# A change to a kernel

A Trainium2 kernel in raw Bass. Each change is traced through the code before it is run; then its result is given, and at the end why.

## The inputs

The reference program's inputs, by name, type and shape:

~~~text
L0_attn_x: float32 [4, 1024, 256]
L0_attn_W_kvd: float32 [256, 64]
L0_attn_b_kvd: float32 [64]
L0_attn_W_ku: float32 [64, 2048]
L0_attn_b_ku: float32 [2048]
L0_attn_W_vu: float32 [64, 2048]
L0_attn_b_vu: float32 [2048]
L0_attn_W_kr: float32 [64, 1024]
L0_attn_b_kr: float32 [1024]
L0_attn_W_qd: float32 [256, 192]
L0_attn_b_qd: float32 [192]
L0_attn_W_qu: float32 [192, 2048]
L0_attn_b_qu: float32 [2048]
L0_attn_W_qr: float32 [192, 1024]
L0_attn_b_qr: float32 [1024]
L0_attn_W_o: float32 [2048, 256]
L0_attn_b_o: float32 [256]
L0_ffn_weight: float32 [256, 256]
L0_ffn_bias: float32 [256]
~~~

## The kernel

This version passes the check below. Parts that the changes do not touch are left out, as marked.

~~~python
from contextlib import ExitStack
import numpy as np
import concourse.bass as bass
from concourse import mybir
F32 = mybir.dt.float32
F32R = mybir.dt.float32r
BF16 = mybir.dt.bfloat16
FP16 = mybir.dt.float16
I32 = mybir.dt.int32
ACT = mybir.ActivationFunctionType
ALU = mybir.AluOpType
AX = mybir.AxisListType
ds = bass.ds
P = 128
NB, SEQ, HID = 4, 1024, 256
NH, HD, RD = 16, 128, 64
KVC, QC = 64, 192
NT = SEQ // P
HALF = SEQ // 2
PAIRS = NH // 2
SCALE = float(np.float32(1.0 / np.sqrt(HD + RD)))
# ... lines 22 to 27 left out
XN_MAX = float(np.sqrt(HID))
SPAN_STEPS = 5
LONG_SHORT = tuple((NT - 1 - n, n) for n in range(NT // 2))
# ... lines 31 to 34 left out
KEY_CHUNKS = {qt: [(c, min(HALF, (qt + 1) * P - c)) for c in range(0, (qt + 1) * P, HALF)] for qt in range(NT)}
KEY_CHUNKS[4] = [(0, 384), (384, 256)]
KEY_COLUMN = {qt: P if qt == 4 else 0 for qt in range(NT)}
# ... lines 38 to 42 left out
LN_TILES = NT // LN_PIECES
# ... lines 44 to 71 left out
LAST_SLOT = ITEM["score", LAST, SCORE_ITEMS - 1] % 2
def is_block(g):
    return 0 <= g < STEPS * BLOCKS
WA = 2 * 2 * P
WK = P
WP_COLS = 2 * WA + 2 * WK
WV_COLS = 2 * 2 * HID
WP_LOADS, WV_LOADS, PARTS_STORES = 3, 2, 4
B_QU, B_KU, B_VU, B_KR, B_QR, B_DOWN = 0, NH, 2 * NH, 3 * NH, 3 * NH + PAIRS, 3 * NH + 2 * PAIRS
COLUMNS = B_DOWN + 2
HEAD_COLUMNS = B_KR
LOAD_HEADS = 4
PARTS = 3
NORM_STEPS = 10
def query_column(part, h, rows):
    return rows * WA + (part * 2 + h) * P
def key_column(part):
    return 2 * WA + part * WK
def wq_part(parts, part):
    return parts[:, 0:2 * WA].rearrange("p (b q h c) -> p q h b c", b=2, q=2, h=2)[:, part]
def wk_part(parts, part):
    return parts[:, key_column(part):][:, 0:WK]
def build(nc, x, W_kvd, b_kvd, W_ku, b_ku, W_vu, b_vu, W_kr, b_kr, W_qd, b_qd, W_qu, b_qu, W_qr, b_qr,
          W_o, b_o, W_ffn, b_ffn, cos_t, sin_t, out):
    wp_dram = nc.dram_tensor("wp_scratch", (PAIRS, P * WA + 64 * (WP_COLS - WA)), F32R).ap()
    wv_dram = nc.dram_tensor("wv_scratch", (PAIRS, 64 * WV_COLS), F32R).ap()
    def wp_rows(p, all_rows):
        flat = wp_dram[ds(p, 1)]
        if all_rows:
            return flat[:, 0:P * WA].rearrange("a (p c) -> (a p) c", p=P).bitcast(F32)
        return flat[:, P * WA:].rearrange("a (p c) -> (a p) c", p=64).bitcast(F32)
    def wv_rows(p):
        return wv_dram[ds(p, 1)].rearrange("a (p q c) -> (a p) q c", p=64, q=2).bitcast(F32)
    def value_rows(values, rows):
        return values[rows, :, :, :].rearrange("p q h n -> p q (h n)").bitcast(F32)
    with ExitStack() as ctx:
        def sb(name, shape, dt=F32):
            return ctx.enter_context(nc.sbuf_tensor(name, shape, dt))
        def sem(name):
            return ctx.enter_context(nc.semaphore(name))
        ident_r, ident_bf, mask_bf = sb("ident", [P, P], F32R), sb("ident_bf", [P, P], BF16), sb("mask_bf", [P, P], BF16)
        ident = ident_r[:, :].bitcast(F32)
        cos, sin = sb("cos", [P, SEQ]), sb("sin", [P, SEQ])
        w_down, ffn_t, bias_out = sb("w_down", [P, 2, QC + KVC]), sb("ffn_t", [P, 2, HID]), sb("bias_out", [P, HID])
# ... lines 116 to 122 stand in the diff
        xn_t = sb("xn_t", [P, 2, SEQ])
        qa_hi, qa_lo = sb("qa_hi", [P, SEQ], F32R), sb("qa_lo", [P, SEQ], F32R)
        qb_kv_hi, qb_kv_lo = sb("qb_kv_hi", [P, SEQ], F32R), sb("qb_kv_lo", [P, SEQ], F32R)
        qb_stack = sb("qb_stack", [P, SEQ], F32R)
        kv_stack = sb("kv_stack", [P, SEQ], F32R)
        kv_nat = sb("kv_nat", [P, NT, 2 * KVC], F32R)
        c_t = [sb(f"c_t{i}", [P, NT, NH]) for i in range(2)]
        shift = sb("shift", [P, NT])
        xn_flat = xn[:, :, :].rearrange("p t n -> p (t n)")
        down_a, down_b = xn_flat[:, 0:SEQ], xn_flat[:, SEQ:2 * SEQ]
        nat_full = down_a[:, 0:NT * KVC].rearrange("p (t c) -> p t c", c=KVC)
        wp = sb("wp", [P, WP_COLS], F32R)
        wv = [sb(f"wv{s}", [P, 2, 2, HID], F32R) for s in range(2)]
        q_hi = [[sb(f"q_hi0{h}", [P, SEQ], F32R) for h in range(2)]]
        q_lo = [[sb(f"q_lo0{h}", [P, SEQ], F32R) for h in range(2)]]
        k_hi = [[sb(f"k_hi0{h}", [P, SEQ], F32R) for h in range(2)]]
        k_lo = [[sb(f"k_lo0{h}", [P, SEQ], F32R) for h in range(2)]]
        swapped, k_rope, q_x, q_y = (sb(n, [P, SEQ]) for n in ("swapped", "k_rope", "q_x", "q_y"))
        row_min, row_sum, row_inv = sb("row_min", [P, 8]), sb("row_sum", [P, 4, 2, 2]), sb("row_inv", [P, 4, 2, 2])
        with ExitStack() as early:
# ... lines 143 to 149 stand in the diff
            first_swapped = ffn_rows[:, :, :, :].rearrange("p a b c -> p (a b c)")
            brow, brow_rest = sb_early("brow", [HEAD_COLUMNS, P]), sb_early("brow_rest", [COLUMNS - HEAD_COLUMNS, P])
            ones, bprod = sb_early("ones", [P, P]), sb_early("bprod", [P, NH])
            qr, kr = sb_early("qr", [P, 2, NH * RD]), sb_early("kr", [P, NH * RD])
            wp_parts = [sb_early(f"wp_parts{i}", [P, WP_COLS], F32R) for i in range(PARTS)]
            wv_parts = [sb_early(f"wv_parts{i}", [P, 2, 2, HID], F32R) for i in range(PARTS)]
        with ExitStack() as plain:
            probs = [plain.enter_context(nc.sbuf_tensor(f"probs{i}", [P, 2, (NT + 1) * P], F32)) for i in range(2)]
        with ExitStack() as short:
            probs_s = [short.enter_context(nc.sbuf_tensor(f"probs_s{i}", [P, 2, 2 * (NT + 1) * P], FP16)) for i in range(2)]
        probs_r = [sb(f"probs_r{i}", [P, 2, (NT + 1) * P], F32R) for i in range(2)]
        probs_hi = sb("probs_hi", [P, TURNED, 512], F32R)
        kv_short = [sb(f"kv_short{i}", [P, NT, KVC], FP16) for i in range(2)]
        u_hi, u_pair = sb("u_hi", [P, 4 * P], F32R), sb("u_pair", [P, 4 * P], F32R)
        acc = sb("acc", [P, NT, HID])
        q_hi.append([sb(f"q_hi1{h}", [P, SEQ], F32R) for h in range(2)])
        q_lo.append([sb(f"q_lo1{h}", [P, SEQ], F32R) for h in range(2)])
        k_hi.append([sb(f"k_hi1{h}", [P, SEQ], F32R) for h in range(2)])
        k_lo.append([sb(f"k_lo1{h}", [P, SEQ], F32R) for h in range(2)])
        ring = [ctx.enter_context(nc.psum_tensor(f"ring{i}", [P, SEQ], F32)) for i in range(2)]
        turn = [ctx.enter_context(nc.psum_tensor(f"turn{i}", [P, 512], F32)) for i in range(2)]
# ... lines 171 to 177 stand in the diff
        wo_loaded = [sem(f"wo_loaded{c}") for c in range(NH // LOAD_HEADS)]
        rope_w_loaded, ffn_loaded, b_rows_loaded, trig_loaded = sem("rope_w_loaded"), sem("ffn_loaded"), sem("b_rows_loaded"), sem("trig_loaded")
        cols_full, cols_ready = sem("cols_full"), sem("cols_ready")
        sizes_ready, span_full, span_step = sem("sizes_ready"), sem("span_full"), sem("span_step")
        norm_step, norm_log, norm_inverse, xn0_ready = sem("norm_step"), sem("norm_log"), sem("norm_inverse"), sem("xn0_ready")
        head_turned, turned_w_ready, fold_full, fold_hi, fold_lo = (
            sem(n) for n in ("head_turned", "turned_w_ready", "fold_full", "fold_hi", "fold_lo"))
        rope_scaled, rope_w_ready = sem("rope_scaled"), sem("rope_w_ready")
        parts_stored = [sem(f"parts_stored{i}") for i in range(1 + PARTS)]
        ffn_step, bias_step, bias_left = sem("ffn_step"), sem("bias_step"), sem("bias_left")
        ring_full = sem("ring_full")
        x_loaded = sem("x_loaded")
        stored = [sem(f"stored{n}") for n in range(BLOCKS)]
        stats_ready, combine_step, log_ready, inverse_ready, refine_step = (
            sem(n) for n in ("stats_ready", "combine_step", "log_ready", "inverse_ready", "refine_step"))
        xn_ready, residual_ready = sem("xn_ready"), sem("residual_ready")
        xnt_ready, down_ready, down_hi, down_lo = sem("xnt_ready"), sem("down_ready"), sem("down_hi"), sem("down_lo")
        linear_ready, c_ready = sem("linear_ready"), sem("c_ready")
        nat_left, nat_hi, nat_ready, short_ready = sem("nat_left"), sem("nat_hi"), sem("nat_ready"), sem("short_ready")
        keys_stacked, queries_stacked = sem("keys_stacked"), sem("queries_stacked")
        first_swap = [sem(f"first_swap{h}") for h in range(2)]
        keys_spread = [sem(f"keys_spread{s}") for s in range(2)]
        wp_loaded, wv_loaded = sem("wp_loaded"), sem("wv_loaded")
        evacuated = sem("evacuated")
        keys_swapped, x_swapped, y_swapped = sem("keys_swapped"), sem("x_swapped"), sem("y_swapped")
        rope_step, hi_step, k_lo_ready = sem("rope_step"), sem("hi_step"), sem("k_lo_ready")
        min_ready = sem("min_ready")
        exp_ready = sem("exp_ready")
        turn_full, turned_hi, turned_ready = sem("turn_full"), sem("turned_hi"), sem("turned_ready")
        u_full, u_hi_ready, u_ready, u_copied = sem("u_full"), sem("u_hi_ready"), sem("u_ready"), sem("u_copied")
        o_full, inv_ready, acc_half, acc_ready = sem("o_full"), sem("inv_ready"), sem("acc_half"), sem("acc_ready")
        block = ctx.enter_context(nc.Block())
        SPREAD_DMAS = 4
        SWAP_DMAS = 4
        ROWS_DMAS, REST_DMAS, ROPE_W_DMAS, STACK_DMAS = 3, 7, 5, 2
        TURN_DMAS = 4
        LOADS = NH // LOAD_HEADS
        cols_ps = o_ps[:, :, :].rearrange("p a b -> p (a b)")
        sizes, span_ps = swapped[:, 0:3 * 2 * KVC].rearrange("p (c d k) -> p c d k", c=3, d=2), cols_ps[:, COLUMNS:COLUMNS + 1]
        fold_ps = (u_ps[:, :], o_ps[:, :, :].rearrange("p a b -> p (a b)"))
        QA, QB, VU, KU = (slice(i * P, (i + 1) * P) for i in range(4))
        KU_BKU = slice(3 * P + 64, 4 * P + 1)
        def parts_of(p):
            return (wp, wv[0]) if p == 0 else (wp_parts[(p - 1) % PARTS], wv_parts[(p - 1) % PARTS])
        def down_part(k):
# ... lines 223 to 227 left out
        def half_tiles(k):
            return slice(k * NT // 2, (k + 1) * NT // 2)
        def natural_columns(slot):
            return ring[slot][:, 0:NT // 2 * P].rearrange("p (t c) -> p t c", c=P)
# ... lines 232 to 251 left out
        def in_heads(columns):
            return columns.rearrange("p (h n) -> p h n", h=2)
# ... lines 254 to 296 left out
        def _(sp):
            def swap_rows(rows, source, signal):
                for a, b in ((rows, rows + 32), (rows + 32, rows)):
                    sp.dma_start(swapped[a:a + 32, :], source[b:b + 32, :]).then_inc(signal, 16)
# ... lines 301 to 323 left out
            def load_wv(m):
# ... lines 325 to 328 left out
                highs = wv_rows(m % PAIRS)[:, 0:1, :].to_broadcast([64, 2, 2 * HID])
                sp.dma_start(value_rows(wv[m % 2], slice(0, 64)), highs).then_inc(wv_loaded, 16)
                sp.dma_start(value_rows(wv[m % 2], slice(64, P)), wv_rows(m % PAIRS)).then_inc(wv_loaded, 16)
            def load_x(b):
                sp.wait_ge(acc_ready, ((b - 1) * PAIRS + 1) * BLOCKS * 2)
                sp.dma_start(x_sb[:, :, :], x[ds(b, 1)].rearrange("a (t p) d -> p (a t) d", p=P)).then_inc(x_loaded, 16)
            def first_swaps():
                sp.wait_ge(ffn_step, 6)
                sp.wait_ge(bias_step, NH + 1)
                for h, (rows, source) in enumerate(((64, q_x), (0, q_y))):
                    sp.wait_ge(evacuated, QUERY_X + h + 1)
                    for a, b in ((rows, rows + 32), (rows + 32, rows)):
                        sp.dma_start(first_swapped[a:a + 32, :], source[b:b + 32, :]).then_inc(first_swap[h], 16)
            def stack(b):
                sp.wait_ge(down_lo, b * 2 + 1)
                for to, source, signal in ((kv_stack, slice(64, P), keys_stacked), (qb_stack, slice(0, 64), queries_stacked)):
                    for rows, part in ((slice(0, 64), qb_kv_hi), (slice(64, P), qb_kv_lo)):
                        sp.dma_start(to[rows, :].bitcast(F32), part[source, :].bitcast(F32)).then_inc(signal, 16)
# ... lines 347 to 383 left out
            def load_heads(turn):
                if turn >= 2:
                    sp.wait_ge(head_turned, (turn - 1) * LOAD_HEADS)
                heads, i = slice(turn * LOAD_HEADS * HD, (turn + 1) * LOAD_HEADS * HD), turn % 2
                for to, source in ((qu_a[i][:, :], W_qu[0:P, heads]), (qb_vu[i][0:64, :], W_qu[P:QC, heads]),
                                   (qb_vu[i][64:P, :], W_vu[:, heads]), (ku[i][0:64, :], W_ku[:, heads])):
                    sp.dma_start(to, source).then_inc(turn_loaded[turn], 16)
            x_tiles = x[0].rearrange("(t p) d -> p t d", p=P)
            sp.dma_start(x_sb[:, 0:NT // 2, :], x_tiles[:, 0:NT // 2, :]).then_inc(x0_loaded[0], 16)
            sp.dma_start(x_sb[:, NT // 2:NT, :], x_tiles[:, NT // 2:NT, :]).then_inc(x0_loaded[1], 16)
# ... lines 394 to 411 left out
        def _(pool):
            def residual(b):
# ... lines 414 to 418 left out
                for t in range(NT):
                    pool.tensor_tensor(x_sb[:, t, :], x_sb[:, t, :], bias_out[:, :], ALU.add).then_inc(residual_ready, 1)
            def combine(b):
# ... lines 422 to 430 left out
                pool.tensor_scalar(squares, squares, 1.0 / HID, EPS, ALU.mult, ALU.add).then_inc(combine_step, 1)
# ... lines 432 to 458 left out
            def step(m):
# ... lines 460 to 470 left out
                    pool.wait_ge(rope_step, (m + 1) * ROPE_OPS + 8)
                    down_low(b + 1, 0)
                    down_low(b + 1, 1)
                rope(pool, m + 1, range(8, 9))
                low_keys(pool, m + 1, 0)
                rope(pool, m + 1, range(9, 10))
                if more and pair == 5:
                    pool.wait_ge(rope_step, (m + 1) * ROPE_OPS + ROPE_OPS)
                    residual(b + 1)
                    pool.wait_ge(residual_ready, (b + 2) * NT)
                if more and pair == 7:
                    short_keys(b + 1)
            def rope_columns(p):
                if p > PARTS:
                    wait_stored(pool, p - PARTS)
                to = parts_of(p)[0]
                done = p * 2
                for part in range(2):
                    for h in range(2):
                        other = slice(64 - 64 * h, P - 64 * h)
                        head = slice((p * 2 + h) * RD, (p * 2 + h + 1) * RD)
                        q_to, k_to = wq_part(to, part)[:, h, :, other], wk_part(to, part)[:, other]
                        if part == 0:
                            pool.tensor_copy(q_to, qr[:, :, head])
                            last = pool.tensor_copy(k_to, kr[:, head])
                        else:
                            pool.tensor_tensor(q_to, qr[:, :, head], wq_part(to, 0)[:, h, :, other].bitcast(F32), ALU.subtract)
                            last = pool.tensor_tensor(k_to, kr[:, head], wk_part(to, 0)[:, other].bitcast(F32), ALU.subtract)
                    last.then_inc(rope_w_ready, 1)
                    pool.wait_ge(rope_w_ready, done + part + 1)
            def load_wo(c):
                pool.dma_start(wo[:, c * LOAD_HEADS:(c + 1) * LOAD_HEADS, :],
                               W_o[c * LOAD_HEADS * P:(c + 1) * LOAD_HEADS * P, :].rearrange("(h p) n -> p h n", p=P)).then_inc(wo_loaded[c], 16)
            def load_rope_w(to, source):
                pool.dma_start(to, source).then_inc(rope_w_loaded, 16)
            def store_parts(p):
                pool.wait_ge(fold_lo, p * 2 + 2)
                parts, values = parts_of(p)
                stored_p = parts_stored[0 if p == 0 else 1 + (p - 1) % PARTS]
                pool.dma_start(wp_rows(p, True), parts[:, 0:WA].bitcast(F32)).then_inc(stored_p, 16)
                pool.dma_start(wp_rows(p, False), parts[0:64, WA:WP_COLS].bitcast(F32)).then_inc(stored_p, 16)
                for part, rows in enumerate((slice(0, 64), slice(64, P))):
                    pool.dma_start(wv_rows(p)[:, part, :], value_rows(values, rows)[:, part, :]).then_inc(stored_p, 16)
            pool.memset(ident[:, :], 0.0).then_inc(ident_made, 1)
            pool.wait_ge(ident_made, 1)
# ... lines 516 to 521 stand in the diff
            pool.wait_ge(ident_made, 5)
            pool.affine_select(out=mask_bf[:, :], in_=mask_bf[:, :], compare_op=ALU.is_ge, fill=MASKED, base=0,
                               pattern=[[-1, P]], channel_multiplier=1).then_inc(ident_made, 1)
            pool.tensor_copy(ident_bf[:, :], ident[:, :]).then_inc(ident_made, 1)
            pool.tensor_copy(nat_wc[:, 0:KVC], ident[:, P - KVC:P]).then_inc(ident_made, 1)
            pool.wait_ge(turn_loaded[0], 16 * TURN_DMAS)
            load_rope_w(qr[:, 0, :], W_qr[0:P, :])
            for rows in (slice(0, 64), slice(64, P)):
                load_rope_w(qr[rows, 1, :], W_qr[P:QC, :])
                load_rope_w(kr[rows, :], W_kr)
            load_wo(1)
            pool.dma_start(ffn, W_ffn.rearrange("(c p) n -> p c n", p=P)).then_inc(ffn_loaded, 16)
            for i, bias in enumerate((b_o, b_ffn)):
                pool.dma_start(b_rows[:, i, :], bias.partition_broadcast(P)).then_inc(b_rows_loaded, 16)
            load_wo(2)
            pool.dma_start(cos[:, :], cos_t).then_inc(trig_loaded, 16)
            pool.dma_start(sin[:, :], sin_t).then_inc(trig_loaded, 16)
            load_wo(3)
            pool.wait_ge(ident_made, 8)
            pool.wait_ge(rope_w_loaded, 16 * ROPE_W_DMAS)
            for rows in range(2):
                last = pool.tensor_scalar(qr[:, rows, :], qr[:, rows, :], -SCALE, None, ALU.mult)
            last.then_inc(rope_scaled, 1)
            pool.wait_ge(rope_scaled, 1)
            for p in range(PAIRS):
                rope_columns(p)
                store_parts(p)
            residual(0)
            pool.wait_ge(residual_ready, NT)
            short_keys(0)
            for m in range(STEPS):
                step(m)
        @block.scalar
        def _(act):
            def leave(what, b, k):
                entry = (what, b, k)
                act.wait_ge(ring_full, ITEM[entry] + 1)
                full = ring[slot_of(entry)][:, :]
                if what == "transpose":
                    act.activation(xn_t[:, k, :], full, ACT.Identity).then_inc(xnt_ready, 1)
                elif what == "down":
                    to, _, _, part = down_part(k)
                    act.activation(to, full, ACT.Identity, bias=b_down[:, part:part + 1]).then_inc(down_ready, 1)
                elif what == "natural":
                    act.wait_ge(c_ready, b * 2 + k + 1)
# ... lines 567 to 585 left out
            def next_apply(b, piece):
                if b < NB:
                    act.wait_ge(refine_step, b * REFINE_STEPS)
                    for t in range(piece * LN_TILES, (piece + 1) * LN_TILES):
                        last = act.activation(xn[:, t, :], x_sb[:, t, :], ACT.Identity, scale=rstd[:, t:t + 1], bias=shift[:, t:t + 1])
# ... lines 591 to 639 left out
            def turned_high(g, i):
# ... lines 641 to 644 left out
                act.activation(probs_hi[:, r % TURNED, 0:width], turn[r % 2][:, 0:width], ACT.Identity, scale=RAISE).then_inc(turned_hi, 1)
# ... lines 646 to 738 left out
            def head_turned_high(i):
# ... lines 740 to 743 left out
                act.activation(turned[i % 2][:, QA], turn[i % 2][:, QA], ACT.Identity)
                once = turn[i % 2][:, P:P + 3 * 64].rearrange("p (a c) -> p a c", c=64).unsqueeze(2).to_broadcast([P, 3, 2, 64])
                act.activation(turned[i % 2][:, P:4 * P].rearrange("p (a b c) -> p a b c", a=3, b=2), once, ACT.Identity).then_inc(turned_w_ready, 1)
            def folded_high(i):
                p, h = divmod(i, 2)
                act.wait_ge(fold_full, i + 1)
                if i == 0:
                    act.wait_ge(ident_made, 8)
# ... lines 752 to 771 left out
            def first_apply():
                act.wait_ge(norm_step, NORM_STEPS)
                for t in range(NT // 2, NT):
                    last = act.activation(xn[:, t, :], x_sb[:, t, :], ACT.Identity, scale=rstd[:, t:t + 1], bias=shift[:, t:t + 1])
                last.then_inc(xn0_ready, 1)
            def load_row(to, source, loaded):
                act.dma_start(to, source).then_inc(loaded, 16)
# ... lines 779 to 854 left out
        def _(dve):
            def leave(what, b, k):
                entry = (what, b, k)
                if what == "natural":
                    dve.wait_ge(ring_full, ITEM[entry] + 1)
                    dve.tensor_tensor(c_t[b % 2][:, half_tiles(k), :], natural_columns(slot_of(entry))[:, :, KVC:KVC + NH],
                                      c0[:, :].unsqueeze(1).to_broadcast([P, NT // 2, NH]), ALU.add).then_inc(c_ready, 1)
                elif what == "linear":
                    if b > 0:
                        dve.wait_ge(residual_ready, b * NT + NT)
                    dve.wait_ge(ring_full, ITEM[entry] + 1)
                    some = half_tiles(k)
                    dve.tensor_tensor(x_sb[:, some, :], ring[slot_of(entry)][:, :].rearrange("p (t n) -> p t n", n=HID), x_sb[:, some, :],
# ... lines 868 to 876 left out
            def next_statistics(b, piece):
                if b < NB:
                    if piece == 0:
                        dve.wait_ge(x_loaded, b * 16)
                    for t in range(piece * LN_TILES, (piece + 1) * LN_TILES):
                        last = dve.bn_stats(stats[:, t, :], x_sb[:, t, :])
# ... lines 883 to 899 left out
            def turned_low(g, i):
# ... lines 901 to 905 left out
                dve.scalar_tensor_tensor(out=probs_low(g, w, first_kt, tiles), in0=turn[r % 2][:, 0:width], scalar=RAISE,
# ... lines 907 to 918 left out
            def accumulate(g, w, h):
# ... lines 920 to 924 left out
                if h == 0:
                    if pair == 0:
                        start = x_sb
                        if (n, w) == (0, 0):
                            dve.wait_ge(linear_ready, b * 2 + 2)
                            dve.wait_ge(residual_ready, b * NT + NT)
# ... lines 931 to 1031 left out
            def key_sizes():
                bits = sizes.bitcast(I32)
                for d in range(2):
                    last = dve.tensor_scalar(sizes[:, 2, d, :], ident[:, P - KVC:P], b_down[:, 1:2], None, ALU.mult)
# ... lines 1036 to 1041 left out
            def key_spans():
# ... lines 1043 to 1052 left out
                dve.tensor_scalar(nat_wc[64:P, 0:KVC], ident[64:P, P - KVC:P], spans[64:P, 2:3], None, ALU.mult).then_inc(span_step, 1)
            def first_statistics():
                for t in range(NT):
                    if t % (NT // 2) == 0:
                        dve.wait_ge(x0_loaded[t // (NT // 2)], 16)
                    last = dve.bn_stats(stats[:, t, :], x_sb[:, t, :])
                last.then_inc(norm_step, 1)
            def first_moments():
# ... lines 1061 to 1068 left out
                dve.tensor_scalar(squares, squares, 1.0 / HID, EPS, ALU.mult, ALU.add).then_inc(norm_step, 1)
# ... lines 1070 to 1084 left out
            def first_rows():
                dve.wait_ge(norm_step, NORM_STEPS)
                for t in range(NT // 2):
                    last = dve.tensor_scalar(xn[:, t, :], x_sb[:, t, :], rstd[:, t:t + 1], shift[:, t:t + 1], ALU.mult, ALU.add)
                last.then_inc(xn0_ready, 1)
            def folded_low(i):
                p, h = divmod(i, 2)
                to = slice(64 * h, 64 * h + 64)
                f, (parts, values) = fold_ps[i % 2], parts_of(p)
                chunks = f[:, 0:130].rearrange("p (b c) -> p b c", b=2)
                dve.wait_ge(fold_hi, i + 1)
                dve.scalar_tensor_tensor(out=wq_part(parts, 1)[:, h, :, to], in0=chunks[:, :, 0:64], scalar=-SCALE,
                                         in1=wq_part(parts, 0)[:, h, :, to].bitcast(F32), op0=ALU.mult, op1=ALU.subtract)
                dve.scalar_tensor_tensor(out=values[64:P, 1, h, :], in0=f[64:P, 256:512], scalar=spans[64:P, 1:2],
                                         in1=values[64:P, 0, h, :].bitcast(F32), op0=ALU.mult, op1=ALU.subtract).then_inc(fold_lo, 1)
            def binary_ffn():
                dve.wait_ge(ffn_loaded, 16)
                dve.tensor_reduce(alpha[:, :], ffn[:, :, :], AX.X, ALU.add, apply_absolute_value=True).then_inc(ffn_step, 1)
                dve.tensor_scalar(ffn_bin[:, :, :], ffn[:, :, :], 0.0, 2.0, ALU.is_ge, ALU.mult).then_inc(ffn_step, 1)
                dve.wait_ge(ffn_step, 2)
                dve.tensor_scalar(alpha[:, :], alpha[:, :], 1.0 / HID, None, ALU.mult).then_inc(ffn_step, 1)
                dve.wait_ge(ffn_step, 3)
                for o in range(2):
                    last = dve.tensor_scalar(ffn_bin[:, o, :], ffn_bin[:, o, :], 1.0, alpha[:, o:o + 1], ALU.subtract, ALU.mult)
                last.then_inc(ffn_step, 1)
                dve.wait_ge(ffn_step, 4)
                dve.tensor_tensor(ffn_bin[:, :, :], ffn_bin[:, :, :], ffn[:, :, :], ALU.subtract).then_inc(ffn_step, 1)
                dve.wait_ge(ffn_step, 5)
                dve.tensor_tensor(ffn_bin[:, :, :], ffn_bin[:, :, :], ffn[:, :, :], ALU.add).then_inc(ffn_step, 1)
            def value_bias(load):
                dve.wait_ge(wo_loaded[load], 16)
                dve.wait_ge(cols_ready, 1)
                for h in range(load * LOAD_HEADS, (load + 1) * LOAD_HEADS):
                    bias = cols[:, B_VU + h:B_VU + h + 1]
                    if h == 0:
                        dve.tensor_scalar(bias_acc[:, :], wo[:, h, :], bias, None, ALU.mult).then_inc(bias_step, 1)
                    else:
                        dve.wait_ge(bias_step, h)
                        dve.scalar_tensor_tensor(out=bias_acc[:, :], in0=wo[:, h, :], scalar=bias, in1=bias_acc[:, :], op0=ALU.mult,
                                                 op1=ALU.add).then_inc(bias_step, 1)
            def output_bias():
                dve.wait_ge(b_rows_loaded, 32)
                dve.tensor_tensor(bias_out[:, :], b_rows[:, 0, :], b_rows[:, 1, :], ALU.add).then_inc(bias_step, 1)
            def bias_leave():
                entry = ("bias", 0, 0)
                full = ring[slot_of(entry)]
                dve.wait_ge(bias_step, NH + 1)
                dve.wait_ge(ring_full, ITEM[entry] + 1)
                dve.tensor_tensor(bias_out[:, :], full[:, 0:HID], bias_out[:, :], ALU.add)
                dve.tensor_scalar(c0[:, :], full[:, HID:HID + NH], SCALE, None, ALU.mult)
                dve.tensor_copy(ffn_t[:, :, :].rearrange("p a c -> p (a c)"), full[:, HALF:SEQ]).then_inc(bias_left, 1)
            first_statistics()
            head_columns()
            first_moments()
            first_refine()
            dve.wait_ge(ident_made, 8)
            value_bias(0)
            bias_columns()
            key_sizes()
            first_rows()
            key_spans()
            folded_low(0)
            folded_low(1)
            value_bias(1)
            folded_low(2)
            first_down_low(0)
            folded_low(3)
            value_bias(2)
            folded_low(4)
            first_down_low(1)
            folded_low(5)
            binary_ffn()
            folded_low(6)
            value_bias(3)
            output_bias()
            folded_low(7)
            rope(dve, 0, range(0, 1))
            folded_low(8)
            rope(dve, 0, range(1, 2))
            folded_low(9)
            rope(dve, 0, range(2, 3))
            bias_leave()
            rope(dve, 0, range(3, 5))
            rope(dve, 0, range(5, 6))
            folded_low(10)
            folded_low(11)
            low_keys(dve, 0, 1)
            low_keys(dve, 0, 0)
            folded_low(12)
            leave("linear", 0, 0)
            folded_low(13)
            rope(dve, 0, range(6, 8))
            folded_low(14)
            folded_low(15)
            leave("linear", 0, 1)
            rope(dve, 0, range(8, 9))
            leave("natural", 0, 0)
            rope(dve, 0, range(9, ROPE_OPS))
# ... lines 1183 to 1186 left out
            turned_low(LAST, 0)
            turned_low(LAST, 1)
            u_low(LAST - 1)
            turned_low(LAST, 2)
            accumulate(LAST - 1, 0, 0)
            invert_sums(LAST)
            accumulate(LAST - 1, 0, 1)
            turned_low(LAST, 3)
            turned_low(LAST, 4)
            accumulate(LAST - 1, 1, 0)
            accumulate(LAST - 1, 1, 1)
            u_low(LAST)
            accumulate(LAST, 0, 0)
            accumulate(LAST, 0, 1)
            accumulate(LAST, 1, 0)
            accumulate(LAST, 1, 1)
        @block.tensor
        def _(pe):
            def slot_left(entry):
                if ITEM[entry] < 2:
                    return
                what, owner, k = ENTRIES[ITEM[entry] - 2]
                if what == "score":
                    pe.wait_ge(min_ready, owner * SCORE_ITEMS + k + 1)
                elif what == "project":
                    pe.wait_ge(evacuated, owner * PROJ_ITEMS + k + 1)
                elif what == "transpose":
                    pe.wait_ge(xnt_ready, owner * 2 + k + 1)
                elif what == "down":
                    pe.wait_ge(down_ready, owner * 2 + k + 1)
                elif what == "linear":
                    pe.wait_ge(linear_ready, owner * 2 + k + 1)
                elif what == "bias":
                    pe.wait_ge(bias_left, 1)
                else:
                    pe.wait_ge(nat_left, owner * 2 + k + 1)
            def begin(what, b, k):
                if b == NB:
                    return
                entry = (what, b, k)
                slot_left(entry)
                to = ring[slot_of(entry)]
                if what == "transpose":
                    if k == 0 and b == 0:
                        pe.wait_ge(xn0_ready, 2)
# ... lines 1232 to 1238 stand in the diff
                    if b == 0 and k == 0:
                        pe.wait_ge(down_loaded, 32)
                    part = down_part(k)[3]
                    for half in range(2):
                        tokens = slice(half * HALF, (half + 1) * HALF)
                        for kc in range(2):
                            mm = pe.matmul(to[:, tokens], w_down[:, kc, part * P:(part + 1) * P], xn_t[:, kc, tokens],
                                           start=(kc == 0), stop=(kc == 1))
                elif what == "linear":
                    for t in range(NT // 2):
                        tokens = slice((k * NT // 2 + t) * P, (k * NT // 2 + t + 1) * P)
                        for kc in range(2):
                            mm = pe.matmul(to[:, t * HID:(t + 1) * HID], xn_t[:, kc, tokens], ffn_t[:, kc, :],
                                           start=(kc == 0), stop=(kc == 1))
                else:
                    if k == 0:
                        pe.wait_ge(down_ready, b * 2 + 2)
                    if b == 0 and k == 0:
                        pe.wait_ge(fold_lo, NH)
                    for t in range(NT // 2):
                        tokens = slice((k * NT // 2 + t) * P, (k * NT // 2 + t + 1) * P)
                        pe.matmul(to[:, t * P:t * P + KVC + NH], down_b[:, tokens], nat_wc[:, :], start=True, stop=False)
                        mm = pe.matmul(to[:, t * P + KVC:t * P + KVC + NH], down_a[:, tokens], wc_a[:, :], start=False, stop=True)
                mm.then_inc(ring_full, 1)
            def first_linear(k, tiles):
                entry = ("linear", 0, k)
                if 0 in tiles:
                    slot_left(entry)
                    pe.wait_ge(bias_left, 1)
                for t in tiles:
                    tokens = slice((k * NT // 2 + t) * P, (k * NT // 2 + t + 1) * P)
                    for kc in range(2):
                        mm = pe.matmul(ring[slot_of(entry)][:, t * HID:(t + 1) * HID], xn_t[:, kc, tokens], ffn_t[:, kc, :],
                                       start=(kc == 0), stop=(kc == 1))
                if NT // 2 - 1 in tiles:
                    mm.then_inc(ring_full, 1)
            def project_pair(m, k):
                entry = ("project", m, k)
                slot_left(entry)
                to = ring[slot_of(entry)]
                if m % PAIRS == 0 and k == QUERY_X:
                    pe.wait_ge(queries_stacked, (m // PAIRS + 1) * (16 * STACK_DMAS))
                    pe.wait_ge(down_lo, (m // PAIRS + 1) * 2)
                if k == 0:
                    if m % PAIRS == 0:
# ... lines 1284 to 1289 left out
                for c in range(2):
# ... lines 1291 to 1299 left out
                    for n, (w, moving) in enumerate(passes):
                        mm = pe.matmul(to[:, tokens], w, moving[:, tokens], start=(n == 0), stop=(n == len(passes) - 1))
                mm.then_inc(ring_full, 1)
# ... lines 1303 to 1312 left out
            def scores(g, x, c):
# ... lines 1314 to 1326 left out
                mm = pe.matmul(to, ql, kh[:, keys], start=False, stop=True, skip_group_check=masked)
                if masked:
                    mm.then_inc(ring_full, 1)
            def turn_group(g, i, *masked):
# ... lines 1331 to 1340 left out
                for t in range(tiles):
                    for h in range(2):
# ... lines 1343 to 1346 left out
                        mm = pe.transpose(turn_r[r % 2][:, (2 * t + h) * P:(2 * t + h + 1) * P],
                                          probs_turned(g, w, h, kt), ident_r[:, :])
                mm.then_inc(turn_full, 1)
# ... lines 1350 to 1365 left out
            def weigh_low(g):
# ... lines 1367 to 1372 left out
                for w, qt in enumerate(LONG_SHORT[g % BLOCKS]):
                    for kt in range(0, qt + 1, 2):
                        ends = w == 1 and kt + 2 > qt
                        for half in range(2):
                            to = u_bank(g)[half * 64:(half + 1) * 64, w * 2 * P:(w + 1) * 2 * P]
                            if kt < qt:
                                mm = pe.matmul(to, values[:, kt + half, :], probs_low(g, w, kt + half, 1), start=False, stop=ends,
                                               tile_position=(0, half * 64), skip_group_check=True)
                            else:
                                mm = pe.matmul(to[:, half * P:(half + 1) * P], values[:, kt, :],
                                               probs_low(g, w, kt, 1)[:, half * P:(half + 1) * P], start=False, stop=ends,
                                               tile_position=(0, half * 64), skip_group_check=True)
                            if ends:
                                mm.then_inc(u_full, 1)
            def output(g, w):
# ... lines 1388 to 1401 left out
                for h in range(2):
                    head = slice((w * 2 + h) * P, (w * 2 + h + 1) * P)
                    pe.matmul(o_bank(g, w)[:, h, :], u_hi[:, head], wv[slot][:, 0, h, :], start=True, stop=False)
                    mm = pe.matmul(o_bank(g, w)[:, h, :], u_pair[:, head], wv[slot][:, 1, h, :], start=False, stop=True)
                mm.then_inc(o_full, 1)
# ... lines 1407 to 1490 left out
                    mask(g, 2)
                    scores(g, 2, 0)
                    turn_group(g - 1, 3)
                    output(g - 2, 0)
                    scores(g, 2, 1)
                    weigh_high(g - 1, 1)
                    turn_group(g - 1, 4)
                    mask(g, 3)
                    scores(g, 3, 0)
                    if pair == 6:
                        begin("linear", b + 1, 0)
                    weigh_high(g - 1, 2)
                    weigh_high(g - 1, 3)
                    if pair == 7:
                        begin("natural", b + 1, 0)
                    weigh_high(g - 1, 4)
                    output(g - 2, 1)
                    turn_group(g, 0)
                    weigh_low(g - 1)
                    if pair == 5:
                        begin("transpose", b + 1, 0)
                    turn_group(g, 1)
                    mask(g + 1, 0)
                else:
                    scores(g, 0, 0)
                    scores(g, 0, 1)
                    turn_group(g - 1, 2, (g, 1))
                    scores(g, 1, 0)
                    weigh_high(g - 1, 0)
                    if pair == 7:
                        begin("natural", b + 1, 1)
                    mask(g, 2)
                    scores(g, 2, 0)
                    scores(g, 2, 1)
                    if pair == 5:
                        begin("transpose", b + 1, 1)
                    if pair == 6:
                        begin("linear", b + 1, 1)
                    weigh_high(g - 1, 1)
                    turn_group(g - 1, 3)
                    mask(g, 3)
                    output(g - 2, 0)
                    turn_group(g - 1, 4)
                    scores(g, 3, 0)
# ... lines 1535 to 1548 stand in the diff
                if i % LOAD_HEADS == 0:
                    pe.wait_ge(wo_loaded[i // LOAD_HEADS], 16)
                if i >= 2:
                    pe.wait_ge(fold_lo, i - 1)
                elif i == 1:
                    pe.wait_ge(span_step, 1)
                w, f = turned[i % 2], fold_ps[i % 2]
                pe.matmul(f[:, 0:65], w[:, QA], w[:, KU_BKU], start=True, stop=True)
                pe.matmul(f[:, 65:130], w[:, QB], w[:, KU_BKU], start=True, stop=True)
                pe.matmul(f[:, 130:131], w[:, KU], cols[:, B_QU + i:B_QU + i + 1], start=True, stop=True)
                pe.matmul(f[:, 256:512], w[:, VU], wo[:, i, :], start=True, stop=True).then_inc(fold_full, 1)
            def biases():
                entry = ("bias", 0, 0)
                to = ring[slot_of(entry)]
                slot_left(entry)
                pe.wait_ge(ident_made, 8)
                pe.wait_ge(bias_step, NH)
                pe.wait_ge(bprod_ready, 1)
                pe.matmul(to[:, 0:HID], ones[:, :], bias_acc[:, :], start=True, stop=True)
                pe.matmul(to[:, HID:HID + NH], ones[:, :], bprod[:, :], start=True, stop=True)
                pe.wait_ge(ffn_step, 6)
                for o in range(2):
                    for k in range(2):
                        mm = pe.transpose(to[:, HALF + k * HID + o * P:HALF + k * HID + (o + 1) * P], ffn_bin[:, o, k * P:(k + 1) * P], ident[:, :])
                mm.then_inc(ring_full, 1)
            def head_columns():
                pe.wait_ge(rows_loaded, 16 * ROWS_DMAS)
                pe.transpose(cols_ps[:, 0:HEAD_COLUMNS], brow[:, :], ident[0:HEAD_COLUMNS, 0:HEAD_COLUMNS]).then_inc(cols_full, 1)
            def rest_columns():
                rest = COLUMNS - HEAD_COLUMNS
                pe.wait_ge(rest_loaded, 16 * REST_DMAS)
                pe.wait_ge(cols_ready, 1)
                pe.transpose(cols_ps[:, HEAD_COLUMNS:COLUMNS], brow_rest[:, :], ident[0:rest, 0:rest]).then_inc(cols_full, 1)
            def key_bounds():
                pe.wait_ge(ident_made, 8)
                pe.wait_ge(sizes_ready, 2)
                for c in range(3):
                    mm = pe.matmul(span_ps, sizes[:, c, :, :].rearrange("p d k -> p (d k)"), ones[:, 0:1], start=(c == 0), stop=(c == 2))
                mm.then_inc(span_full, 1)
            pe.wait_ge(ident_made, 2)
            head_columns()
            turn_head(0)
            turn_head(1)
            rest_columns()
            turn_head(2)
# ... lines 1594 to 1668 left out
def kernel(**inputs):
# ... lines 1670 to 1679 left out
    out = nc.dram_tensor("out_0", (NB, SEQ, HID), F32, kind="ExternalOutput").ap()
# ... lines 1681 to 1683 left out
~~~

## The check

Each version is built for the chip and then run in the instruction-level simulator with its race detector on. The run must end, and the outputs must be finite and agree with the reference within bounds. A version can fail by a data race, a semaphore race, a deadlock, NaN or inf, wrong values, a read of memory that it has not written, or a refusal by the build. The simulator fills memory that was never written with NaN and refuses most reads of bytes that still belong to an earlier tile. The race detector takes semaphore waits and drains, with what follows from them, as order. Queue order serves between TensorE's matmuls and transposes, except in the row-tile case below; on another engine it does not order a compute instruction's write after an earlier compute instruction's read, whatever the distance. It also counts as data races, when nothing orders them, two engines on one PSUM bank and 32-partition quadrant, reads included; two matmuls from different row tiles of one tiling mode into one bank and quadrant; and two Pool instructions in which different Q7 cores both read or both write the same 16 partitions, the cores being counted from each operand's start partition. A wait on an engine's compute instruction covers its earlier compute instructions. Most reads of SBUF or PSUM bytes last written under another tensor's name are refused, padding included.

## Change 1, to the kernel above

~~~diff
--- before.py
+++ after.py
@@ -116,7 +116,10 @@
         cols = sb("cols", [P, COLUMNS])
         bias_p, wc_a, c0, nat_wc = sb("bias_p", [P, PAIRS, 3]), sb("wc_a", [P, NH]), sb("c0", [P, NH]), sb("nat_wc", [P, KVC + NH])
         spans = sb("spans", [P, 4])
-        x_sb, xn = sb("x_sb", [P, NT, HID]), sb("xn", [P, NT, HID])
+        x_sb = sb("x_sb", [P, NT, HID])
+        with ExitStack() as plain_rows:
+            xn = plain_rows.enter_context(nc.sbuf_tensor("xn", [P, NT, HID], F32))
+        xn_r = sb("xn_r", [P, NT, HID], F32R)
         stats, moments = sb("stats", [P, NT, 6]), sb("moments", [P, 3, NT])
         var_eps, log, rstd, newton = (sb(n, [P, NT]) for n in ("var_eps", "log", "rstd", "newton"))
         b_down = cols[:, B_DOWN:B_DOWN + 2]
@@ -143,7 +146,10 @@
             def sb_early(name, shape, dt=F32):
                 return early.enter_context(nc.sbuf_tensor(name, shape, dt))
             wo = sb_early("wo", [P, NH, HID])
-            qu_a, qb_vu, ku = ([sb_early(f"{n}{i}", [P, LOAD_HEADS * HD]) for i in range(2)] for n in ("qu_a", "qb_vu", "ku"))
+            with ExitStack() as plain_heads:
+                qu_a, qb_vu, ku = ([plain_heads.enter_context(nc.sbuf_tensor(f"{n}{i}", [P, LOAD_HEADS * HD], F32)) for i in range(2)]
+                                   for n in ("qu_a", "qb_vu", "ku"))
+            qu_a_r, qb_vu_r, ku_r = ([sb_early(f"{n}_r{i}", [P, LOAD_HEADS * HD], F32R) for i in range(2)] for n in ("qu_a", "qb_vu", "ku"))
             turned = [sb_early(f"turned{i}", [P, 4 * P + 1]) for i in range(2)]
             ffn_rows, ffn_bin, alpha = sb_early("ffn_rows", [P, 2, 2, HID]), ffn_t, sb_early("alpha", [P, 2])
             ffn, b_rows, bias_acc = ffn_rows[:, 0, :, :], ffn_rows[:, 1, :, :], sb_early("bias_acc", [P, HID])
@@ -171,7 +177,7 @@
         turn_r = [bank[:, :].bitcast(F32R) for bank in turn]
         u_ps = ctx.enter_context(nc.psum_tensor("u_ps", [P, 512], F32))
         o_ps = ctx.enter_context(nc.psum_tensor("o_ps", [P, 2, HID], F32))
-        ident_made = sem("ident_made")
+        ident_made, halves_cleared = sem("ident_made"), sem("halves_cleared")
         x0_loaded = [sem(f"x0_loaded{i}") for i in range(2)]
         rows_loaded, rest_loaded, bprod_ready = sem("rows_loaded"), sem("rest_loaded"), sem("bprod_ready")
         down_loaded, turn_loaded = sem("down_loaded"), [sem(f"turn_loaded{i}") for i in range(NH // LOAD_HEADS)]
@@ -516,6 +522,8 @@
             pool.affine_select(out=ident_r[:, :], in_=ident_r[:, :], compare_op=ALU.not_equal, fill=1.0, base=0,
                                pattern=[[-1, P]], channel_multiplier=1).then_inc(ident_made, 1)
             load_wo(0)
+            for tile in ku:
+                pool.memset(tile[64:P, :], 0.0).then_inc(halves_cleared, 1)
             pool.memset(mask_bf[:, :], 0.0).then_inc(ident_made, 1)
             pool.memset(ones[:, :], 1.0).then_inc(ident_made, 1)
             pool.memset(nat_wc[:, :], 0.0).then_inc(ident_made, 1)
@@ -1232,7 +1240,7 @@
                     elif k == 0:
                         pe.wait_ge(xn_ready, b * LN_PIECES)
                     for t in range(NT):
-                        mm = pe.transpose(to[:, t * P:(t + 1) * P], xn[:, t, k * P:(k + 1) * P], ident[:, :])
+                        mm = pe.transpose(to[:, t * P:(t + 1) * P].bitcast(F32R), xn_r[:, t, k * P:(k + 1) * P], ident_r[:, :])
                 elif what == "down":
                     if k == 0:
                         pe.wait_ge(xnt_ready, b * 2 + 2)
@@ -1535,14 +1543,16 @@
             def turn_head(i):
                 load, source = i // LOAD_HEADS, i // LOAD_HEADS % 2
                 columns = slice(i % LOAD_HEADS * HD, (i % LOAD_HEADS + 1) * HD)
-                to = turn[i % 2]
+                to = turn_r[i % 2]
+                if i == 0:
+                    pe.wait_ge(halves_cleared, 2)
                 if i % LOAD_HEADS == 0:
                     pe.wait_ge(turn_loaded[load], 16 * TURN_DMAS)
                 if i >= 2:
                     pe.wait_ge(turned_w_ready, i - 1)
-                pe.transpose(to[:, QA], qu_a[source][:, columns], ident[:, :])
-                pe.transpose(to[:, P:2 * P], qb_vu[source][:, columns], ident[:, :])
-                mm = pe.transpose(to[:, 2 * P:2 * P + 64], ku[source][0:64, columns], ident[0:64, 0:64])
+                pe.transpose(to[:, QA], qu_a_r[source][:, columns], ident_r[:, :])
+                pe.transpose(to[:, P:2 * P], qb_vu_r[source][:, columns], ident_r[:, :])
+                mm = pe.transpose(to[:, 2 * P:3 * P], ku_r[source][:, columns], ident_r[:, :])
                 mm.then_inc(head_turned, 1)
             def fold(i):
                 pe.wait_ge(turned_w_ready, i + 1)
~~~

### Trace

1. The hunks in order.
- Hunk 1: `xn` (F32, [128, 8, 256]) is allocated in a scope that closes at once; `xn_r` (F32R, same shape) is allocated directly after it.
- Hunk 2: `qu_a`, `qb_vu`, `ku` (two each, [128, 512] F32) move into the closed scope `plain_heads`; `qu_a_r`, `qb_vu_r`, `ku_r` (F32R) follow through `sb_early`.
- Hunk 3: new semaphore `halves_cleared`.
- Hunk 4: Pool memsets `ku[0][64:128]` and `ku[1][64:128]` to 0, each adding 1 to `halves_cleared`.
- Hunk 5: the "transpose" item reads `xn_r` and `ident_r` and writes an F32R view of `ring`.
- Hunk 6: `turn_head` writes `turn_r`, waits for `halves_cleared >= 2` at i = 0, reads the `_r` tensors, and the third transpose grows from 64 partitions and columns 256:320 to 128 partitions and columns 256:384.

2. Addresses and space. `xn` takes 8 × 256 × 4 = 8192 bytes a partition. Its scope frees them and `xn_r` asks for 8192 next, so the design is that the two names cover the same bytes. The six head tiles take 512 × 4 = 2048 bytes each, 12288 in all, and the `_r` tiles are created in the same order (`qu_a` 0, 1, `qb_vu` 0, 1, `ku` 0, 1), so each pairs with its plain twin. Net growth is zero if the freed bytes are reused, and no space sum is needed. The alternative placement is taken up in step 4.

3. Who writes `qu_a_r`, `qb_vu_r`, `ku_r` under those names? The loads are in `load_heads`: `(qu_a[i][:, :], W_qu[0:P, heads])`, `(qb_vu[i][0:64, :], ...)`, `(qb_vu[i][64:P, :], ...)`, `(ku[i][0:64, :], W_ku[:, heads])`, each `sp.dma_start(to, source).then_inc(turn_loaded[turn], 16)`. All four destinations carry the plain names. The new memset is `pool.memset(tile[64:P, :], 0.0)` for `tile in ku`, again the plain name. The `_r` names are new in this diff, and the lines left out are unchanged by it, so they cannot contain them. Every use of `qu_a_r`, `qb_vu_r` and `ku_r` is therefore in the diff: the allocation and three transposes that read them. No instruction writes them.

4. The first read. The TensorE program starts `pe.wait_ge(ident_made, 2)`, `head_columns()`, `turn_head(0)`. For i = 0: load = 0, source = 0, columns 0:128, `to = turn_r[0]`. It waits for `halves_cleared >= 2` and `turn_loaded[0] >= 64`, then issues `pe.transpose(to[:, QA], qu_a_r[0][:, 0:128], ident_r[:, :])`. The bytes it reads were last written by the DMA into `qu_a0`. The check refuses most reads of bytes last written under another tensor's name, and `qu_a_r0` is a different tensor from `qu_a0`. If the allocator placed `qu_a_r0` elsewhere instead, the read meets bytes never written under that name, which falls in the same class. Either placement stops at this instruction, on every schedule.

5. Does the existing aliasing weaken this? `probs`, `probs_s` and `probs_r` are allocated through the same closed-scope pattern. The helpers that use them, `probs_turned` and `probs_low`, and the exp writes are in lines left out, so it cannot be seen under which names those bytes are written and read. This is the main uncertainty of the forecast. The printed rule and the printed new lines give a refusal. By contrast `ident = ident_r[:, :].bitcast(F32)` and `turn_r` are views of one tensor and keep its name.

6. `xn_r`. The writers are `dve.tensor_scalar(xn[:, t, :], x_sb[:, t, :], ...)` for t = 0..3, `act.activation(xn[:, t, :], ...)` for t = 4..7, `next_apply` for later batches, and `down_a`, `down_b` as views of `xn_flat`. All use the name `xn`. After `pe.wait_ge(xn0_ready, 2)` the transposes read `xn_r[:, t, 0:128]` for t = 0..7. The order is given by the unchanged waits, but the name differs from the writer's. This is the same fault a second time, later in the TensorE program than `turn_head(0)`.

7. The memsets and their neighbours. Do they race with the loads? The DMAs write `ku[i][0:64]`, the memsets partitions 64:128: disjoint. The reader is ordered by `pe.wait_ge(halves_cleared, 2)`, and two increments of 1 come from one engine with 2 as the total, so only the full count meets the wait. On Pool, the preceding compute is `affine_select` on `ident_r` and the following is `memset(mask_bf)`; both are other tensors. The race rule counts cores from each operand's start partition: the new memsets start at partition 64, so core 0 writes partitions 64..79, which core 4 writes in a full-height memset. The two `ku` memsets use the same mapping as each other. Against `ident`, `mask_bf`, `ones` and `nat_wc` the bytes differ; whether the rule reaches across different tensors is not settled by its wording. The Trainium skill, "GPSIMD Engine Reference", warns of stale reads of what another core wrote in the previous instruction, and no Pool instruction reads `ku`. This is a possible race at most.

8. Deadlock? The memsets have no wait in front beyond `pool.wait_ge(ident_made, 1)`, which Pool itself meets. `ident_made` counts are untouched: 1, 2, then 3, 4, 5 before `wait_ge(ident_made, 5)`, then 6, 7, 8. No cycle arises.

9. PSUM layout. `turn[i % 2]` is [128, 512] F32, one bank. The writes cover columns 0:128, 128:256 and now 256:384, inside 512. `head_turned_high` reads `QA` and `P:P + 3 * 64`, that is 128:320; columns 320:384 hold the transposed zeros and are not read. For i = 2, `wait_ge(turned_w_ready, 1)` frees bank `turn[0]`; for i = 5, source = 1, columns 128:256, wait 4; for i = 15, source = 1, columns 384:512, wait 14. These waits are unchanged and cover the wider write, since a wait on the last activation covers the earlier one. All three transposes now span 128 rows, so no row-tile conflict appears.

10. Legality of the operands. F32R input, F32R identity and F32R PSUM output agree in dtype, and the Trainium skill, "PSUM — Partial Sum Buffer", states that a transpose writes its input dtype uncast, here 4 bytes. The full 128 × 128 form matches `pe.transpose(turn_r[...], probs_turned(...), ident_r[:, :])`. The DMAs keep F32 on both sides, so the SP queue does no cast. Whether the build demands a rounding producer for an F32R operand, the Trainium skill does not say; with the alias the builder sees no producer at all. Whether an F32R transpose loses low bits of unrounded weights is likewise not stated, and would matter only after step 4.

11. Weighing. First and certain on every schedule: the read of `qu_a_r0` in `turn_head(0)`, whose bytes were written as `qu_a0`. Second, the same fault on `xn_r`. Possible only: a Pool core-mapping race (step 7), a build refusal or a loss of precision (step 10). The unseen use of the `probs` aliases leaves room for a pass. The forecast is a refused read of bytes belonging to another tensor.

Verdict before the run: it reads memory that it has not written, or goes out of bounds (chance of passing: 30 in 100).

### Result

The version failed with a data race.

~~~text
RaceCondition: Serialization hazard (Pool instruction with Q7 core 4 writing SBUF partitions 64-79 then Pool instruction with Q7 core 0 writing SBUF partitions 64-79): the earlier instruction is Pool instruction #7 and engine Pool is only synchronized with Pool instructions through #5 when the current instruction issues; two Q7 cores both reading, or both writing, the same 16 SBUF partitions at the same time can corrupt data and hang the Pool engine (seen on trn2 hardware). Make the Pool engine wait for the earlier instruction's completion before it issues the current one.
Earlier instruction:
I-844 :  PL TensorScalarAffineSelect out=[dt.float32r@ident_set:[[128, 128], [1, 128]]] in=[R[Pool_val_1065353216_845], dt.float32r@ident_set:[[128, 128], [1, 128]]] base=0 pattern=[[-1, 128]] channel_multiplier=1 compare_op=AluOpType.not_equal fill_value=nan  update:S[ident_made]++1
Current instruction:
I-848 :  PL Memset out=[dt.float32@ku0_set+32768:[[512, 64], [1, 512]]] mode=Const constant=0  update:S[halves_cleared]++1
~~~

## Trying a fix

Step 7 named this and left it open: I-844 `affine_select` lets core 4 write partitions 64-79, I-848 `ku0` memset lets core 0, and nothing waits for `ident_made` 2. The full-height `mask_bf` memset after the `ku` pair repeats it in reverse. Waits on both sides of the pair close both gaps.

~~~diff
--- before.py
+++ after.py
@@ -523,6 +523,8 @@
                                pattern=[[-1, P]], channel_multiplier=1).then_inc(ident_made, 1)
             load_wo(0)
+            pool.wait_ge(ident_made, 2)
             for tile in ku:
                 pool.memset(tile[64:P, :], 0.0).then_inc(halves_cleared, 1)
+            pool.wait_ge(halves_cleared, 2)
             pool.memset(mask_bf[:, :], 0.0).then_inc(ident_made, 1)
             pool.memset(ones[:, :], 1.0).then_inc(ident_made, 1)
~~~

The first wait covers `affine_select`, the second covers both `ku` memsets before the mapping changes back for `mask_bf`. Both counts, 2 and 2, are reached by earlier Pool instructions, so no deadlock arises, and no total or buffer changes. The remaining risk is a fault hidden so far: the refusal of reads through `qu_a_r0` or `xn_r` that the trace expected, or altered values. The kernel's own `probs` and `probs_r` pair makes that refusal less likely. Chance of passing: 80 in 100.

The patched version passed the check.

The pass confirms the two waits together; no run tested either alone, and the patched version was not run on a chip. The patch cures the fault and keeps the whole change, but gives up Pool overlap on both sides of the pair. "nothing waits for `ident_made` 2" is false: `pe.wait_ge(ident_made, 2)` does; no Pool wait did. The try's hint from `probs` and `probs_r` rests on helpers and writes in lines left out, so the printed code does not show it. Placing the pair after `pool.wait_ge(ident_made, 5)` would need one new wait.

## Why change 1 failed

The check's rule decides the case: two Pool instructions not ordered by a wait or an explicit drain may not have different Q7 cores both write the same 16 partitions, even in different tensors. Before the change the neighbouring compute operands all started at partition 0, so their mappings agreed. The message reports corruption and hangs seen on trn2 hardware. The Trainium skill, "GPSIMD Engine Reference", confirms that consecutive Pool instructions are no barrier between cores.

The trace in hindsight. Step 7 had the right cores and partitions, then dropped them: "whether the rule reaches across different tensors is not settled by its wording". It ended at "a possible race at most". The check's rule speaks only of "the same 16 partitions", and the step never tested whether a Pool wait covers `affine_select`. The printed `pool.wait_ge(ident_made, 1)` stands before it and the next Pool wait is for 5, so the race was certain, and it comes before `turn_head(0)` can pass `halves_cleared`. Step 11 should have ranked it first.

The refusals forecast in steps 4 and 6, the first called certain in step 11, were false: "Either placement stops at this instruction, on every schedule." The patched version keeps `qu_a_r`, `qb_vu_r`, `ku_r` and `xn_r`, written only under the plain names, and the simulator accepts the reads. Why is not shown. Step 5 saw the `probs_r` pattern, whose uses are in lines left out, but still held that the printed rule and lines "give a refusal", which the pass shows to be false. The counts in steps 2, 8 and 9 hold.

To carry over. When a Pool compute instruction is added whose operand starts at a partition other than that of a Pool compute instruction before or after it, map cores from each start partition. If different cores both read or both write one 16-partition group, look for a Pool wait or an explicit drain that covers the earlier instruction before the later one issues. The check counts the clash even across different tensors.
